# A change to a kernel

A Trainium2 kernel in raw Bass. Each change is traced through the code before it is run; then its result is given, and at the end why.

## The inputs

From the reference program:

~~~python
kernel_name = 'mk_perceiver_d4_seqx_r4_5959c8'
~~~

The reference program's inputs, by name, type and shape:

~~~text
x: float32 [16, 64, 256]
ctx_1024: float32 [16, 1601, 256]
mask_BxSxS2_bk0: bool [16, 64, 1601]
L0_xattn_w_q: float32 [256, 256]
L0_xattn_w_k: float32 [256, 256]
L0_xattn_w_v: float32 [256, 256]
L0_xattn_w_o: float32 [256, 256]
L0_attn_Wq: float32 [4, 256, 256]
L0_attn_bq: float32 [4, 256]
L0_attn_Wk: float32 [4, 256, 256]
L0_attn_bk: float32 [4, 256]
L0_attn_Wv: float32 [4, 256, 256]
L0_attn_bv: float32 [4, 256]
L0_attn_Wo: float32 [4, 256, 256]
L0_attn_bo: float32 [4, 256]
L0_attn_W1: float32 [4, 256, 1024]
L0_attn_b1: float32 [4, 1024]
L0_attn_W2: float32 [4, 1024, 256]
L0_attn_b2: float32 [4, 256]
L0_attn_ln1_s: float32 [4, 256]
L0_attn_ln1_b: float32 [4, 256]
L0_attn_ln2_s: float32 [4, 256]
L0_attn_ln2_b: float32 [4, 256]
L0_attn_lnf_s: float32 [256]
L0_attn_lnf_b: float32 [256]
L0_ffn_gate_w: float32 [8, 256]
L0_ffn_W1: float32 [8, 256, 256]
L0_ffn_b1: float32 [8, 256]
L0_ffn_W2: float32 [8, 256, 256]
L0_ffn_b2: float32 [8, 256]
L1_xattn_Wq: float32 [256, 256]
L1_xattn_Wk: float32 [256, 256]
L1_xattn_Wv: float32 [256, 256]
L1_xattn_gru_wih: float32 [768, 256]
L1_xattn_gru_whh: float32 [768, 256]
L1_xattn_gru_bih: float32 [768]
L1_xattn_gru_bhh: float32 [768]
L1_xattn_slot_norm_w: float32 [256]
L1_xattn_input_norm_w: float32 [256]
L1_attn_w_qkv: float32 [768, 256]
L1_attn_b_qkv: float32 [768]
L1_attn_w_o: float32 [256, 256]
L1_attn_b_o: float32 [256]
L1_ffn_integration_weight: float32 [256]
L1_ffn_mu: float32 [256]
L1_ffn_router_w1: float32 [256, 64]
L1_ffn_router_b1: float32 [64]
L1_ffn_router_w2: float32 [64, 8]
L1_ffn_router_b2: float32 [8]
L1_ffn_halt_w1: float32 [256, 64]
L1_ffn_halt_b1: float32 [64]
L1_ffn_halt_w2: float32 [64, 1]
L1_ffn_halt_b2: float32 [1]
L1_ffn_expert_w1: float32 [8, 512, 64]
L1_ffn_expert_b1: float32 [8, 64]
L1_ffn_expert_w2: float32 [8, 64, 768]
L1_ffn_expert_b2: float32 [8, 768]
L1_ffn_shared_w1: float32 [512, 64]
L1_ffn_shared_b1: float32 [64]
L1_ffn_shared_w2: float32 [64, 768]
L1_ffn_shared_b2: float32 [768]
L1_ffn_shared_weight: float32 []
L1_ffn_refine_w1: float32 [256, 512]
L1_ffn_refine_b1: float32 [512]
L1_ffn_refine_w2: float32 [512, 256]
L1_ffn_refine_b2: float32 [256]
L2_xattn_Wq: float32 [256, 256]
L2_xattn_Wkv: float32 [512, 256]
L2_xattn_Wo: float32 [256, 256]
L2_xattn_nbias: float32 [1]
L2_attn_Wq: float32 [256, 256]
L2_attn_bq: float32 [256]
L2_attn_Wk: float32 [256, 256]
L2_attn_bk: float32 [256]
L2_attn_Wv: float32 [256, 256]
L2_attn_bv: float32 [256]
L2_attn_Wo: float32 [256, 256]
L2_attn_bo: float32 [256]
L2_attn_projection: float32 [16, 64, 16]
L2_ffn_gate_w: float32 [16, 256]
L2_ffn_expert_bias: float32 [16]
L2_ffn_w_gate: float32 [16, 256, 256]
L2_ffn_w_up: float32 [16, 256, 256]
L2_ffn_w_down: float32 [16, 256, 256]
L2_ffn_shared_gate_w: float32 [256, 256]
L2_ffn_shared_up_w: float32 [256, 256]
L2_ffn_shared_down_w: float32 [256, 256]
L3_xattn_Wq: float32 [256, 256]
L3_xattn_bq: float32 [256]
L3_xattn_Wk: float32 [256, 256]
L3_xattn_bk: float32 [256]
L3_xattn_Wv: float32 [256, 256]
L3_xattn_bv: float32 [256]
L3_attn_W_attn: float32 [768, 256]
L3_attn_b_attn: float32 [768]
L3_attn_W_proj: float32 [256, 256]
L3_attn_b_proj: float32 [256]
L3_attn_rel_emb: float32 [32, 16]
L3_ffn_weight_q: int8 [256, 256]
L3_ffn_weight_scale: float32 [256]
L3_ffn_bias: float32 [256]
~~~

## The kernel

This version passes the check below. Parts that the changes do not touch are left out, as marked.

~~~python
from contextlib import ExitStack, contextmanager
import numpy as np
import concourse.bass as bass
from concourse import mybir
F32 = mybir.dt.float32
BF16 = mybir.dt.bfloat16
U8 = mybir.dt.uint8
I8 = mybir.dt.int8
I32 = mybir.dt.int32
U32 = mybir.dt.uint32
ACT = mybir.ActivationFunctionType
ALU = mybir.AluOpType
AX = mybir.AxisListType.X
P = 128
B = 16
S = 64
D = 256
KT = D // P
T = B * S // P
# ... lines 20 to 32 left out
def signals(nc, stage, names):
    held = [nc.alloc_semaphore(f"{stage}_{n}") for n in names.split()]
    yield held
    nc.clear_and_free_semaphores(held)
    nc.all_engine_barrier()
class Steps:
    def __init__(self, eng, sem):
        self.eng, self.sem, self.n = eng, sem, 0
    def done(self, ins):
        self.n += 1
        ins.then_inc(self.sem, 1)
    def wait(self):
        self.eng.wait_ge(self.sem, self.n)
# ... lines 46 to 56 left out
def layernorm(nc, env, stage, src, nat, dst_T, loads=()):
    HALF = T // 2
    with signals(nc, stage, "loaded own stats std shift_ready rows_act rows_dve turned act_out "
# ... lines 60 to 62 left out
        with nc.Block() as block:
            @block.sync
            def _(sp):
                load_all(sp, loads, loaded)
            @block.vector
            def _(dve):
# ... lines 69 to 72 left out
                def aggregate(half):
                    steps.wait()
                    for t in range(HALF * half, HALF * (half + 1)):
                        nc.vector.bn_aggr(env.mv[:, t, :], env.bn[:, t, :]).then_inc(stats, 1)
                def invert(half):
                    ts = slice(HALF * half, HALF * (half + 1))
                    dve.wait_ge(std_ready, half + 1)
# ... lines 80 to 85 left out
                nc.vector.scalar_tensor_tensor(
                    out=env.shift[:, :], in0=env.mv[:, 0:HALF, 0], scalar=-1.0,
                    in1=env.rstd[:, 0:HALF], op0=ALU.mult, op1=ALU.mult).then_inc(shift_ready, 1)
# ... lines 89 to 95 left out
                for half in range(2 if dst_T is not None else 0):
                    dve.wait_ge(turned, 2 * half + 2)
# ... lines 98 to 100 left out
            def _(act):
                def deviations(half):
                    ts = slice(HALF * half, HALF * (half + 1))
                    act.wait_ge(stats, HALF * (half + 1))
                    nc.scalar.activation(env.std[:, ts], env.mv[:, ts, 1], ACT.Sqrt,
                                         bias=env.eps5[:, 0:1]).then_inc(std_ready, 1)
# ... lines 107 to 114 left out
                for half in range(2 if dst_T is not None else 0):
                    act.wait_ge(turned, 2 * half + 1)
                    nc.scalar.copy(dst_T[:, 0, half * NH:(half + 1) * NH],
                                   env.ps[:, 2 * half, :]).then_inc(act_out, 1)
            @block.tensor
            def _(pe):
                for t in range(T if dst_T is not None else 0):
                    half, at = t // HALF, t % HALF * P
                    if half == 0:
                        pe.wait_ge(rows_act, t + 1)
                    else:
                        pe.wait_ge(rows_dve, t - HALF + 1)
                    for f in range(KT):
                        last = nc.tensor.transpose(env.ps[:, 2 * half + f, at:at + P],
                                                   nat[:, t, f * P:(f + 1) * P], env.ident)
                        if t % HALF == HALF - 1:
                            last.then_inc(turned, 1)
def turn_rows(nc, env, stage, nat, dst_T, loads=()):
    with signals(nc, stage, "loaded turned act_out dve_out") as (loaded, turned, act_out, dve_out):
        with nc.Block() as block:
            @block.sync
            def _(sp):
                load_all(sp, loads, loaded)
            @block.tensor
            def _(pe):
                for half in range(2):
                    for f in range(KT):
                        for t in range(4):
                            last = nc.tensor.transpose(
                                env.ps[:, 2 * half + f, t * P:(t + 1) * P],
                                nat[:, 4 * half + t, f * P:(f + 1) * P], env.ident)
                        last.then_inc(turned, 1)
            @block.vector
            def _(dve):
                for half in range(2):
                    dve.wait_ge(turned, 2 * half + 2)
                    nc.vector.tensor_copy(dst_T[:, 1, half * NH:(half + 1) * NH],
                                          env.ps[:, 2 * half + 1, :]).then_inc(dve_out, 1)
            @block.scalar
            def _(act):
                for half in range(2):
                    act.wait_ge(turned, 2 * half + 1)
                    nc.scalar.copy(dst_T[:, 0, half * NH:(half + 1) * NH],
                                   env.ps[:, 2 * half, :]).then_inc(act_out, 1)
def add_turned(nc, env, stage, src_T, dst):
    with signals(nc, stage, "turned added") as (turned, added):
        with nc.Block() as block:
            @block.tensor
            def _(pe):
                for t in range(T):
                    for f in range(KT):
                        last = nc.tensor.transpose(env.ps[:, t, f * P:(f + 1) * P],
                                                   src_T[:, f, t * P:(t + 1) * P], env.ident)
                    last.then_inc(turned, 1)
            @block.vector
            def _(dve):
                for t in range(T):
                    dve.wait_ge(turned, t + 1)
                    nc.vector.tensor_tensor(dst[:, t, :], dst[:, t, :], env.ps[:, t, 0:D],
                                            ALU.add).then_inc(added, 1)
def linear_T(nc, env, stage, parts, loads=()):
    groups = []
    for in_T, w, out_T, bias, func in parts:
# ... lines 178 to 186 left out
    with signals(nc, stage, "loaded product act_out dve_out") as (
            loaded, product, act_out, dve_out):
        with nc.Block() as block:
            @block.sync
            def _(sp):
                load_all(sp, loads, loaded)
            @block.tensor
            def _(pe):
                for g, (in_T, w, out_T, bias, func, m, rows, c) in enumerate(groups):
                    if g >= 8:
                        if on_act[g - 8]:
                            pe.wait_ge(act_out, act_before[g - 7])
# ... lines 199 to 208 left out
            def _(act):
                for g, (in_T, w, out_T, bias, func, m, rows, c) in enumerate(groups):
                    if not on_act[g]:
                        continue
                    act.wait_ge(product, g + 1)
                    kind = {None: ACT.Identity, "relu": ACT.Relu, "gelu": ACT.Gelu}[func]
                    nc.scalar.activation(
                        out_T[0:rows, m, c * NH:(c + 1) * NH], env.ps[0:rows, g % 8, :], kind,
                        bias=bias[0:rows, m:m + 1] if bias is not None else env.zero[0:rows, 0:1],
                    ).then_inc(act_out, 1)
# ... lines 219 to 234 left out
def linear_rows(nc, env, stage, in_T, parts, loads=()):
# ... lines 236 to 239 left out
            def _(sp):
                load_all(sp, loads, loaded)
            @block.tensor
            def _(pe):
                for g, (t, w, bias, dst) in enumerate(groups):
                    if g >= 8:
                        pe.wait_ge(taken, g - 7)
                    kts = w.shape[1]
                    for k in range(kts):
                        last = nc.tensor.matmul(env.ps[:, g % 8, 0:D], in_T[:, k, t * P:(t + 1) * P],
                                                w[:, k, :], start=(k == 0), stop=(k == kts - 1))
                    last.then_inc(product, 1)
            @block.vector
            def _(dve):
                for g, (t, w, bias, dst) in enumerate(groups):
                    out, put = dst(t), env.ps[:, g % 8, 0:D]
                    if len(out.shape) == 3:
                        put, bias = (x.rearrange("p (a b) -> p a b", a=out.shape[1])
                                     for x in (put, bias))
                    dve.wait_ge(product, g + 1)
                    nc.vector.tensor_tensor(out, put, bias, ALU.add).then_inc(taken, 1)
def project_add(nc, env, stage, act_T, w, bias, dst, loads=(), also=None, scale=None):
    kts = w.shape[1]
    with signals(nc, stage, "loaded own product added") as (
            loaded, own, product, added):
        with nc.Block() as block:
            @block.sync
            def _(sp):
                load_all(sp, loads, loaded)
            @block.tensor
            def _(pe):
                for t in range(T):
                    for k in range(kts):
                        last = nc.tensor.matmul(env.ps[:, t, 0:D], act_T[:, k, t * P:(t + 1) * P],
                                                w[:, k, :], start=(k == 0), stop=(k == kts - 1))
                    last.then_inc(product, 1)
            @block.vector
            def _(dve):
# ... lines 278 to 281 left out
                for t in range(T):
# ... lines 283 to 296 left out
                    nc.vector.tensor_tensor(dst[:, t, :], dst[:, t, :], put,
                                            ALU.add).then_inc(added, 1)
# ... lines 299 to 308 left out
        for after, item in extra_ups + extra_downs:
# ... lines 310 to 327 left out
def run_experts(nc, env, stage, plan, w_in, w_out, bias, hid_T, weigh, loads_in, loads_out,
# ... lines 329 to 331 left out
    with signals(nc, stage, "in_even in_odd out_even out_odd product silu hidden down added "
                 + names) as sems:
        in_even, in_odd, out_even, out_odd, product, silu, hidden, down, added = sems[0:9]
        own = sems[9:]
        in_sem, out_sem = (in_even, in_odd), (out_even, out_odd)
        number = {e: i for i, e in enumerate(order)}
        with nc.Block() as block:
# ... lines 339 to 352 left out
            def _(pool):
                pool_part(pool, own)
            @block.tensor
            def _(pe):
                for item in plan.seq:
# ... lines 358 to 374 left out
                    elif kind == "down":
# ... lines 376 to 379 left out
                        for j, t in enumerate(plan.tiles(item)):
                            if plan.down_at[item] >= 2 and j % 2 == 0:
                                pe.wait_ge(added, plan.down_count(item, j) - 7)
# ... lines 383 to 410 left out
            def _(dve):
                for item in plan.seq:
# ... lines 413 to 422 left out
                    elif kind in ("down", "bias"):
                        for j, t in enumerate(plan.tiles(item)):
                            if j % 2 == 0:
                                dve.wait_ge(down, plan.down_count(item, j + 1))
                            if plan.added_before(item, j):
                                dve.wait_ge(added, plan.added_before(item, j))
                            nc.vector.scalar_tensor_tensor(
# ... lines 430 to 432 left out
                                op1=ALU.add).then_inc(added, 1)
# ... lines 434 to 439 left out
def l0_xattn(nc, env, d):
    mem, sb = scoped(nc, "x0")
    with mem:
        wk, wv = (sb(n, [P, KT, D]) for n in ("wk", "wv"))
        wo = sb("wo", [P, 4, D])
        with ExitStack() as inner:
# ... lines 446 to 454 left out
                    def _(dve):
                        nc.vector.memset(wo[:, :, :], 0.0).then_inc(cleared, 1)
            layernorm(nc, env, "x0_ln", env.x, env.h, env.h_T, loads=[
# ... lines 458 to 469 left out
def l0_attn(nc, env, d):
# ... lines 471 to 473 left out
    HALF = T // 2
    with mem:
# ... lines 476 to 478 left out
        ln1, ln2 = sb("ln1", [P, 2, KT]), sb("ln2", [P, 2, KT])
        bq, b1 = sb("bq", [P, KT]), sb("b1", [P, FT])
        bk, bv, bo, b2 = (sb(n, [P, D]) for n in ("bk", "bv", "bo", "b2"))
        pos, lnf = sb("pos", [P, D]), sb("lnf", [P, 2, D])
# ... lines 483 to 489 left out
        layer_loads = [(wq[:, :, :], lambda i: wview(d["L0_attn_Wq"][i])),
# ... lines 491 to 495 left out
                       (ln1[:, 0, :], lambda i: d["L0_attn_ln1_s"][i]),
                       (ln1[:, 1, :], lambda i: d["L0_attn_ln1_b"][i])]
# ... lines 498 to 500 left out
                      (ln2[:, 1, :], lambda i: d["L0_attn_ln2_b"][i]),
                      (b1[:, :], lambda i: d["L0_attn_b1"][i]),
                      (w1[:, :, :], lambda i: wview(d["L0_attn_W1"][i])),
                      (b2[:, :], lambda i: d["L0_attn_b2"][i].partition_broadcast(P)),
                      (w2[:, :, :], lambda i: wview(d["L0_attn_W2"][i]))]
        layernorm(nc, env, "e0_in", env.x, env.h, None, loads=[
            (pos[:, :], d["pos"]),
# ... lines 508 to 515 stand in the diff
                    steps = Steps(dve, own)
                    for t in range(T):
                        nc.vector.scalar_tensor_tensor(
                            out=y[:, t, :], in0=env.h[:, t, :], scalar=float(D) ** 0.5,
                            in1=pos[:, :], op0=ALU.mult, op1=ALU.add).then_inc(y_set, 1)
                    for t in range(HALF):
                        dve.wait_ge(y_set, t + 1)
                        steps.done(nc.vector.bn_stats(env.bn[:, t, :], y[:, t, :]))
                    steps.wait()
                    for t in range(HALF):
                        nc.vector.bn_aggr(env.mv[:, t, :], env.bn[:, t, :]).then_inc(stats, 1)
                    dve.wait_ge(std_ready, 1)
                    steps.done(nc.vector.reciprocal(env.rstd[:, 0:HALF], env.std[:, 0:HALF]))
                    steps.wait()
                    for t in range(HALF):
                        nc.vector.tensor_scalar(
                            env.h[:, t, :], y[:, t, :], env.mv[:, t, 0:1],
                            env.rstd[:, t:t + 1], ALU.subtract, ALU.mult
                        ).then_inc(rows_ready, 1)
                @block.scalar
                def _(act):
                    act.wait_ge(stats, HALF)
                    nc.scalar.activation(env.std[:, 0:HALF], env.mv[:, 0:HALF, 1], ACT.Sqrt,
                                         bias=env.eps5[:, 0:1]).then_inc(std_ready, 1)
                    for f in range(KT):
                        act.wait_ge(turned, f + 1)
                        nc.scalar.activation(
                            env.h_T[:, f, 0:NH], env.ps[:, f, :], ACT.Identity,
                            scale=ln1[:, 0, f:f + 1], bias=ln1[:, 1, f:f + 1]
                        ).then_inc(act_out, 1)
                @block.tensor
                def _(pe):
                    pe.wait_ge(rows_ready, HALF)
                    for f in range(KT):
                        for t in range(HALF):
                            last = nc.tensor.transpose(
                                env.ps[:, f, t * P:(t + 1) * P], env.h[:, t, f * P:(f + 1) * P],
                                env.ident)
                        last.then_inc(turned, 1)
                @block.gpsimd
                def _(pool):
                    nc.gpsimd.memset(v_own[:, :, :, :, :], 0.0).then_inc(zeroed, 1)
                    pool.wait_ge(zeroed, 1)
# ... lines 559 to 564 stand in the diff
                work += [("norm1", 1, f, "act") for f in range(KT)]
            work += [("query", c, m, "act") for m in range(KT)]
            work += [("key_value", t, 0, "dve") for t in range(c * HALF, (c + 1) * HALF)]
        def states(c):
            return [("state", t, f, "dve") for t in range(c * HALF, (c + 1) * HALF)
                    for f in range(KT)]
        def nums_dens(c):
            return [(kind, c, f, engine) for f in range(KT)
# ... lines 573 to 580 left out
        work += turned_ups(1) + [("norm1", 0, f, "act") for f in range(KT)] + rows_of("down", 1)
        at = {w[0:3]: g for g, w in enumerate(work)}
        def taken_by(engine, kind, i, j=0):
# ... lines 584 to 587 left out
        with nc.Fori(0, 4) as i:
            with signals(nc, "e0_layer", "late next own stats std rows_ready product act_out "
                         "dve_out k_in q_exped k_exped k_positive k_ready q_ready scaled "
                         "y_biased") as (
                    late, next_in, own, stats, std_ready, rows_ready, product, act_out, dve_out,
                    k_in, q_exped, k_exped, k_positive, k_ready, q_ready, scaled,
                    y_biased):
                with nc.Block() as block:
                    @block.sync
                    def _(sp):
                        for dst, src in late_loads:
                            sp.dma_start(dst, src(i)).then_inc(late, 16)
                        sp.wait_ge(product, at["key_value", T - 1, 0] + 1)
                        sp.wait_ge(act_out, taken_by("act", "query", 1, KT - 1))
                        sp.wait_ge(dve_out, taken_by("dve", "key_value", T - 1))
                        for dst, src in layer_loads:
                            sp.dma_start(dst, src((i + 1) % 4)).then_inc(next_in, 16)
                        sp.wait_ge(late, 16 * len(late_loads))
                        sp.wait_ge(next_in, 16 * len(layer_loads))
                    @block.gpsimd
                    def _(pool):
                        pool.wait_ge(late, 16 * len(late_loads))
                        for norm, bias in ((0, bo), (1, b2)):
                            for c in range(2):
                                pool.wait_ge(rows_ready, HALF * (normed[2, c] if norm else 1))
                                ts = slice(c * HALF, (c + 1) * HALF)
                                nc.gpsimd.tensor_tensor(
                                    y[:, ts, :], y[:, ts, :],
                                    bias[:, :].unsqueeze(1).broadcast_to([P, HALF, D]),
                                    ALU.add).then_inc(y_biased, 1)
                    @block.tensor
                    def _(pe):
                        for g, (kind, a, j, _) in enumerate(work):
                            put = env.ps[:, g % 8, :]
                            if g >= 8:
                                before = work[g - 8]
                                if before[3] == "act":
                                    pe.wait_ge(act_out, taken_by("act", *before[0:3]))
                                else:
                                    pe.wait_ge(dve_out, taken_by("dve", *before[0:3]))
                            if kind in ("norm1", "norm2"):
                                pe.wait_ge(rows_ready, HALF * normed[int(kind[-1]), a])
# ... lines 630 to 633 left out
                            elif kind == "query":
                                if a:
                                    pe.wait_ge(act_out, taken_by("act", "norm1", 1, KT - 1))
# ... lines 637 to 653 left out
                            elif kind == "den":
                                pe.wait_ge(scaled, a + 1)
# ... lines 656 to 673 left out
                            elif kind == "up":
                                pe.wait_ge(act_out, taken_by("act", "norm2", a, KT - 1))
# ... lines 676 to 680 left out
                            else:
                                pe.wait_ge(act_out, taken_by("act", "up", a // HALF, FT - 1))
# ... lines 683 to 689 left out
                    def _(act):
                        def deviations(norm, c):
                            act.wait_ge(stats, HALF * normed[norm, c])
                            nc.scalar.activation(env.std[:, c * HALF:(c + 1) * HALF],
                                                 env.mv[:, c * HALF:(c + 1) * HALF, 1], ACT.Sqrt,
                                                 bias=env.eps5[:, 0:1]).then_inc(std_ready, 1)
                        def turned(kind, c, affine):
                            for f in range(KT):
                                act.wait_ge(product, at[kind, c, f] + 1)
                                nc.scalar.activation(
                                    env.h_T[:, f, c * NH:(c + 1) * NH], bank(kind, c, f),
                                    ACT.Identity, scale=affine[:, 0, f:f + 1],
                                    bias=affine[:, 1, f:f + 1]).then_inc(act_out, 1)
                        def dens(c):
                            for f in range(KT):
# ... lines 705 to 707 left out
                                nc.scalar.activation(den_T[:, f, :], bank("den", c, f),
                                                     ACT.Identity, bias=env.eps6[:, 0:1]
                                                     ).then_inc(act_out, 1)
                        def hidden(c):
                            if c:
                                act.wait_ge(product, at["down", HALF - 1, 0] + 1)
                            for m in range(FT):
                                if c and m == FT // 2 + 1:
                                    deviations(1, 0)
                                act.wait_ge(product, at["up", c, m] + 1)
                                nc.scalar.activation(hid_T[:, m, :], bank("up", c, m), ACT.Relu,
# ... lines 719 to 726 stand in the diff
                                act.wait_ge(product, at["query", c, m] + 1)
                                nc.scalar.activation(qe_T[:, m, cols], put, ACT.Exp,
# ... lines 729 to 734 stand in the diff
                            act.wait_ge(k_exped, c + 1)
                            nc.scalar.activation(k_nat[:, ts, :], k_nat[:, ts, :], ACT.Relu
                                                 ).then_inc(k_positive, 1)
                        nc.scalar.activation(env.shift[:, 0:1], env.eps5[:, 0:1], ACT.Sqrt)
                        dens(0)
                        dens(1)
                        act.wait_ge(late, 16 * len(late_loads))
                        deviations(2, 0)
                        turned("norm2", 0, ln2)
                        hidden(0)
                        deviations(2, 1)
                        turned("norm2", 1, ln2)
                        hidden(1)
                        act.wait_ge(next_in, 16 * len(layer_loads))
                        turned("norm1", 0, ln1)
                    @block.vector
                    def _(dve):
                        steps = Steps(dve, own)
                        def normalise(norm, c):
                            ts = range(c * HALF, (c + 1) * HALF)
                            for t in ts:
                                steps.done(nc.vector.bn_stats(env.bn[:, t, :], y[:, t, :]))
                            steps.wait()
                            for t in ts:
                                nc.vector.bn_aggr(env.mv[:, t, :], env.bn[:, t, :]
                                                  ).then_inc(stats, 1)
                            dve.wait_ge(std_ready, normed[norm, c])
                            half = slice(c * HALF, (c + 1) * HALF)
                            steps.done(nc.vector.reciprocal(env.rstd[:, half], env.std[:, half]))
                            steps.wait()
                            for t in ts:
                                nc.vector.tensor_scalar(
                                    env.h[:, t, :], y[:, t, :], env.mv[:, t, 0:1],
                                    env.rstd[:, t:t + 1], ALU.subtract, ALU.mult
                                ).then_inc(rows_ready, 1)
# ... lines 770 to 783 left out
                        def elu(c):
                            cols = slice(c * NH, (c + 1) * NH)
                            dve.wait_ge(act_out, taken_by("act", "query", c, KT - 1))
# ... lines 787 to 791 left out
                            ts = slice(c * HALF, (c + 1) * HALF)
# ... lines 793 to 797 left out
                        def take_states(c):
                            if c:
                                dve.wait_ge(product, at["num", 0, KT - 1] + 1)
                            for t in range(c * HALF, (c + 1) * HALF):
                                for f in range(KT):
# ... lines 803 to 808 left out
                                    nc.vector.tensor_tensor(
                                        kv_bd[:, u:u + 2, f, :], put[:, :, 0:P],
                                        env.same_head.unsqueeze(1).broadcast_to([P, 2, P]),
# ... lines 812 to 815 left out
                            for f in range(KT):
                                ins = nc.vector.tensor_tensor(
                                    qe_T[:, f, cols].rearrange("p (u s) -> p u s", s=S),
                                    q_T[:, f, cols].rearrange("p (u s) -> p u s", s=S),
                                    ksum[:, f, :].unsqueeze(2).broadcast_to([P, 2 * HALF, S]),
                                    ALU.mult)
                                steps.done(ins) if f == 0 else ins.then_inc(scaled, 1)
                        def attention(c):
                            for f in range(KT):
                                dve.wait_ge(act_out, taken_by("act", "den", c, f))
                                steps.done(nc.vector.reciprocal(den_T[:, f, :], den_T[:, f, :]))
# ... lines 827 to 845 left out
                        attention(0)
                        take_states(1)
                        add_rows("out", 0)
                        normalise(2, 0)
                        attention(1)
                        add_rows("out", 1)
                        normalise(2, 1)
# ... lines 853 to 874 stand in the diff
    steps.wait()
    for t in range(T):
        steps.done(nc.vector.max_index(i8[:, t, :], m8[:, t, :], probs[:, t, :]))
    steps.done(nc.vector.tensor_copy(weights, m8[:, :, 0:2]))
    steps.wait()
    steps.done(nc.vector.tensor_copy(i_f[:, :, :], i8[:, :, 0:2]))
    steps.wait()
    for k in range(2):
        steps.done(nc.vector.tensor_tensor(
            chosen[:, :, k, :], env.iota8.unsqueeze(1).broadcast_to([P, T, experts]),
            i_f[:, :, k:k + 1].broadcast_to([P, T, experts]), ALU.is_equal))
    steps.wait()
def row_softmax(nc, dve, logits, top, total, n, exped, shifted, steps):
    steps.done(nc.vector.tensor_reduce(top, logits, AX, ALU.max))
    steps.wait()
    nc.vector.tensor_tensor(logits, logits, top.unsqueeze(2).broadcast_to([P, T, n]),
                            ALU.subtract).then_inc(shifted, 1)
# ... lines 892 to 894 left out
    steps.done(nc.vector.reciprocal(total, total))
    steps.wait()
    steps.done(nc.vector.tensor_tensor(logits, logits, total.unsqueeze(2).broadcast_to([P, T, n]),
                                       ALU.mult))
    steps.wait()
def l0_ffn(nc, env, d):
    E = 8
    CAP = int(1.25 * N / E)
    env.l1 = next_inputs = L1Inputs(nc, env, d)
    mem, sb = scoped(nc, "f0")
    with mem:
# ... lines 906 to 913 left out
        both, tmp = sb("both", [P, T, E]), sb("tmp", [P, T, E])
        hid_T, comb_T = sb("hid_T", [P, KT, N]), sb("comb_T", [E, N])
        ps = env.ps
        layernorm(nc, env, "f0_ln", env.x, env.h, env.h_T, loads=[
# ... lines 918 to 934 left out
        def pe_part(pe, item, own, product, hidden, down, added):
            logits, steps_in, shifted, exped, picked, counted, weighed = own
# ... lines 937 to 961 left out
            elif item in BIAS:
                pe.wait_ge(hidden, plan.group(TURN, 1) + 1)
                for j, t in enumerate(plan.tiles(item)):
                    if j % 2 == 0:
                        pe.wait_ge(added, plan.down_count(item, j) - 7)
# ... lines 967 to 969 left out
        def act_part(act, item, own, product, hidden):
            logits, steps_in, shifted, exped, picked, counted, weighed = own
            if item == ("up", 0, 0):
                act.wait_ge(shifted, 1)
# ... lines 974 to 979 left out
        def dve_part(dve, item, own):
            logits, steps_in, shifted, exped, picked, counted, weighed = own
# ... lines 982 to 1022 left out
        self.both = sb("both", [P, 2 * 2 * CT * S])
# ... lines 1024 to 1061 left out
def l1_xattn(nc, env, d):
# ... lines 1063 to 1068 left out
    UNITS = [(b, c, range(PER * c, min(PER * (c + 1), CT))) for c in range(2) for b in range(2)]
# ... lines 1070 to 1084 left out
        at = 8 * (g + 1) + sum(counts[:k])
        return [c for c in range(at, at + counts[k]) if c < 2 * B]
    given = env.l1
    whh, norm, gb, both = given.whh, given.norm, given.gb, given.both
# ... lines 1089 to 1093 left out
    with given.mem:
        with mem:
# ... lines 1096 to 1105 left out
            std, rs = sb("std", [P, P]), sb("rs", [P, P])
# ... lines 1107 to 1129 left out
                    def _(pool):
                        nc.gpsimd.memset(ssq[:, :, CT - 1], 0.0).then_inc(ssq_cleared, 1)
# ... lines 1132 to 1179 left out
            with signals(nc, "s1", l1_turns) as (
# ... lines 1181 to 1222 left out
                with nc.Block() as block:
# ... lines 1224 to 1346 left out
                    def _(act):
# ... lines 1348 to 1364 left out
                        def prepare(h):
                            act.wait_ge(ssq_done, h + 1)
                            nc.scalar.activation(std[:, :], ps[:, 7, 0:P], ACT.Sqrt, scale=1.0 / D,
                                                 bias=env.eps6[:, 0:1]).then_inc(std_ready, 1)
# ... lines 1369 to 1378 left out
                        def exponentials(h):
                            lane = h % LANES
                            for u, (b, c, tiles) in enumerate(UNITS):
                                act.wait_ge(shifted, NU * h + u + 1)
# ... lines 1383 to 1430 left out
                    def _(dve):
# ... lines 1432 to 1448 left out
                        def finish_prepare(h):
                            lane = h % LANES
                            dve.wait_ge(std_ready, h + 1)
# ... lines 1452 to 1478 left out
                        def shift(h, u):
                            lane = h % LANES
                            b, c, tiles = UNITS[u]
                            ts = slice(tiles[0], tiles[-1] + 1)
# ... lines 1483 to 1488 left out
                            nc.vector.scalar_tensor_tensor(
                                out=less[lane][:, b, ts], in0=top[lane][:, b, ts], scalar=-1.0,
                                in1=rs_s[lane][:, b, ts], op0=ALU.mult, op1=ALU.mult
                                ).then_inc(shifted, 1)
                        def weigh(h, u):
                            lane = h % LANES
                            b, c, tiles = UNITS[u]
                            ts = slice(tiles[0], tiles[-1] + 1)
# ... lines 1497 to 1584 left out
def self_attention(nc, env, stage, w, b_col, b_rows, wo, scale, bias, also, sb):
    HALF = T // 2
# ... lines 1587 to 1601 left out
    with signals(nc, stage, "own bias_ready product act_taken dve_taken cleared v_taken based "
# ... lines 1603 to 1605 left out
        with nc.Block() as block:
# ... lines 1607 to 1624 left out
            def _(pe):
# ... lines 1626 to 1660 left out
                def turn(n):
# ... lines 1662 to 1664 left out
                    for m in range(KT):
# ... lines 1666 to 1670 left out
                        last.then_inc(turned, 1)
# ... lines 1672 to 1825 left out
        self.order, self.at = [], {}
        self.filled, self.by_act, self.by_dve = [0], [0], [0]
    def add(self, slot, parts, by_act, by_dve):
        self.at[slot] = len(self.order)
# ... lines 1830 to 1915 left out
        for it in range(ITERS):
# ... lines 1917 to 1939 left out
                def _(dve):
                    nc.vector.memset(eb2[:, :], 0.0).then_inc(pads, 1)
                    nc.vector.memset(sw2[HD:P, :], 0.0).then_inc(pads, 1)
                    nc.vector.memset(chosen_T[:, :, :], 0.0).then_inc(pads, 1)
                    nc.vector.memset(sh_T[HD:P, :], 0.0).then_inc(pads, 1)
                    dve.wait_ge(pads, 4)
                    nc.vector.memset(sh_T[HD:HD + 1, :], 1.0).then_inc(pads, 1)
                @block.sync
                def _(sp):
                    for dst, src in first:
                        sp.dma_start(dst, src).then_inc(first_in, 16)
                    sp.wait_ge(pads, 2)
                    for dst, src in later:
                        sp.dma_start(dst, src).then_inc(later_in, 16)
# ... lines 1954 to 2274 left out
def sparse_context(nc, env, stage, d, ctx_T, q_T, att, w_k, w_v, nb, sb):
    UNITS = [list(range(t, min(t + 2, CT))) for t in range(0, CT, 2)]
# ... lines 2277 to 2293 left out
        steps = [[("k", row, u), ("v", row, u)] for u in range(NU)]
# ... lines 2295 to 2325 left out
    with signals(nc, stage, names) as (
# ... lines 2327 to 2329 left out
        with nc.Block() as block:
# ... lines 2331 to 2496 left out
            def _(dve):
                steps = Steps(dve, own)
                def take_values(f):
                    _, row, g = f
                    bank, r = filler_bank(number[f]), row % 2
                    ts, keys = UNITS[g], unit_keys(g)[-1][2]
# ... lines 2503 to 2510 left out
                def mask(row, u):
                    n, ts = units_before(row, u), UNITS[u]
# ... lines 2513 to 2556 left out
def softmax_context(nc, env, stage, d, ctx_T, q_T, att, top_bc, w_k, w_v, sc, sb):
    UNITS = [list(range(t, min(t + 2, CT))) for t in range(0, CT, 2)]
# ... lines 2559 to 2608 left out
        at, n = CHUNKS[g // KT]
# ... lines 2610 to 2617 left out
    with signals(nc, stage, names) as (
# ... lines 2619 to 2629 left out
        with nc.Block() as block:
            @block.sync
            def _(sp):
                for row in range(1, B):
                    if row > 1:
                        sp.wait_ge(k_done, (row - 1) * KG)
                        sp.wait_ge(v_done, (row - 1) * VG)
                    sp.dma_start(ctx_T[row % 2][:, :, :], wview(d["ctx_T"][row])
                                 ).then_inc(ctx_in[row % 2], 16)
                for r in range(2):
                    sp.wait_ge(ctx_in[r], 16 * ((B - 1 + r) // 2))
# ... lines 2641 to 2851 left out
            def _(dve):
                steps = Steps(dve, own)
                def take_values(f):
                    _, row, g = f
                    ts, keys = UNITS[g], unit_keys(g)[-1][2]
# ... lines 2857 to 2969 left out
            def _(pe):
                for t in range(T):
                    for k, rows in enumerate(blocks):
                        last = nc.tensor.matmul(env.ps[:, t, 0:D], rows[:, t * P:(t + 1) * P],
                                                w[:, k, :], start=(k == 0),
                                                stop=(k == len(blocks) - 1))
                    last.then_inc(product, 1)
            @block.vector
            def _(dve):
                for t in range(T):
                    dve.wait_ge(product, t + 1)
                    nc.vector.tensor_tensor(dst[:, t, :], dst[:, t, :], env.ps[:, t, 0:D], ALU.add
                                            ).then_inc(added, 1)
# ... lines 2983 to 2996 left out
                    def _(dve):
                        nc.vector.memset(wo[:, :, :], 0.0).then_inc(cleared, 1)
# ... lines 2999 to 3007 left out
                    def _(dve):
                        nc.vector.tensor_scalar(nb[:, 1:2], nb[:, 0:1], -float(DH) ** 0.5, None,
                                                ALU.mult).then_inc(ready, 1)
# ... lines 3011 to 3046 left out
                def _(pool):
                    for half in range(KT):
                        nc.gpsimd.tensor_tensor(
                            proj[:, half, :, :], proj[:, half, :, :],
                            env.head_of.unsqueeze(2).broadcast_to([P, HPT, F]),
                            ALU.mult).then_inc(placed, 1)
                    nc.gpsimd.memset(v_aug[:, :, :, 2 * DH:2 * DH + 1], 1.0).then_inc(placed, 1)
                @block.scalar
                def _(act):
                    for n in range(2):
                        act.wait_ge(summed, n + 1)
                        nc.scalar.activation(ssq[:, n, :], ssq[:, n, :], ACT.Sqrt,
                                             bias=env.zero[:, 0:1]).then_inc(std_ready, 1)
# ... lines 3060 to 3105 left out
                def _(dve):
                    for g in range(0, len(groups), 2):
                        dve.wait_ge(product, g + 1)
                        nc.vector.tensor_scalar(target(*groups[g]), ps[:, g % 8, :], 0.0, 0.1,
                                                ALU.max, ALU.add).then_inc(dve_out, 1)
                @block.scalar
                def _(act):
                    for g in range(1, len(groups), 2):
                        act.wait_ge(product, g + 1)
                        nc.scalar.activation(target(*groups[g]), ps[:, g % 8, :], ACT.Relu
                                             ).then_inc(act_high, 1)
                        act.wait_ge(act_high, g // 2 + 1)
                        nc.scalar.add(target(*groups[g]), target(*groups[g]), env.tenth
                                      ).then_inc(act_out, 1)
# ... lines 3120 to 3195 left out
    env.l3 = next_inputs = L3Inputs(nc, env, d)
    mem, sb = scoped(nc, "f2")
    with mem:
        gate, bias = sb("gate", [P, KT, E]), sb("bias", [P, E])
# ... lines 3200 to 3340 left out
                    def _(sp):
                        for n in range(RING, T):
                            sp.wait_ge(u_done, n - RING + 1)
                            for b in range(2):
                                given.load_columns(sp, n, b)
                            for b in range(2):
                                given.load_rows(sp, n, b)
                    @block.gpsimd
                    def _(pool):
                        nc.gpsimd.tensor_tensor(
                            env.x[:, :, :], env.x[:, :, :],
                            given.bv[:, :].unsqueeze(1).broadcast_to([P, T, D]), ALU.add
                            ).then_inc(based, 1)
# ... lines 3354 to 3527 left out
        bias = sb("bias", [P, 4, KT * 2 * S])
# ... lines 3529 to 3541 left out
                def _(pool):
                    nc.gpsimd.memset(rel_bd[:, :, :], 0.0).then_inc(zeroed, 1)
                @block.sync
                def _(sp):
                    sp.wait_ge(zeroed, 1)
                    for r in range(4):
                        sp.dma_start(rel_bd[r * NB:(r + 1) * NB, r, :],
                                     d["L3_attn_rel_emb"]).then_inc(table, 16)
                @block.tensor
                def _(pe):
                    pe.wait_ge(table, 4 * 16)
                    for g in range(S // 4):
                        last = nc.tensor.matmul(ps[:, g // 8, (g % 8) * 4 * H:(g % 8 + 1) * 4 * H],
                                                onehot[:, g, :], rel_bd[:, :, :], start=True,
                                                stop=True)
                    last.then_inc(product, 1)
# ... lines 3558 to 3581 left out
        wscale, bias = sb("wscale", [P, D]), sb("bias", [P, D])
# ... lines 3583 to 3595 left out
                def _(act):
                    nc.scalar.copy(w16[:, :, :], w8[:, :, :].bitcast(I8)).then_inc(cast, 1)
                    nc.scalar.copy(ident16[:, :], env.ident).then_inc(cast, 1)
                    for t in range(T):
                        act.wait_ge(turned, t + 1)
                        nc.scalar.copy(x_T[:, :, t * P:(t + 1) * P],
                                       ps[:, t % 2, :].bitcast(BF16)[:, 0:2 * P].rearrange(
                                           "p (k n) -> p k n", k=KT)).then_inc(x_out, 1)
# ... lines 3604 to 3687 left out
    at, where, arrays = 0, {}, []
# ... lines 3689 to 3697 left out
        env = Env()
        env.x = sb("x", [P, T, D])
        env.h = sb("h", [P, T, D])
        env.h_T = sb("h_T", [P, KT, N])
        env.rows = sb("rows", [P, T, D])
        env.bn, env.mv = sb("bn", [P, T, 6]), sb("mv", [P, T, 2])
        env.std, env.rstd = sb("std", [P, T]), sb("rstd", [P, T])
        env.shift = sb("shift", [P, T // 2])
        consts = sb("consts", [P, d["consts"].shape[1]])
        env.ident = consts[:, where["ident"][0]:where["ident"][1]]
        env.ones = consts[:, where["ones"][0]:where["ones"][1]]
        env.same_head = consts[:, where["same_head"][0]:where["same_head"][1]]
        env.own_head = consts[:, where["own_head"][0]:where["own_head"][1]]
        env.den_rows = consts[:, where["den_rows"][0]:where["den_rows"][1]]
        env.head_of = consts[:, where["head_of"][0]:where["head_of"][1]]
        env.excluded = consts[:, where["excluded"][0]:where["excluded"][1]]
        env.parity = consts[:, where["parity"][0]:where["parity"][1]]
        env.iota8 = consts[:, where["iota8"][0]:where["iota8"][1]]
        env.valid_last = consts[:, where["valid_last"][0]:where["valid_last"][1]]
        env.cross = consts[:, where["cross"][0]:where["cross"][1]]
        env.which_head = consts[:, where["which_head"][0]:where["which_head"][1]]
        env.tenth = consts[:, where["tenth"][0]:where["tenth"][1]]
        env.block_of = consts[:, where["block_of"][0]:where["block_of"][1]]
        env.zero = consts[:, where["zero"][0]:where["zero"][1]]
        env.eps5 = consts[:, where["eps5"][0]:where["eps5"][1]]
        env.eps6 = consts[:, where["eps6"][0]:where["eps6"][1]]
        env.ps = mem.enter_context(nc.psum_tensor("ps", [P, 8, NH], F32))
# ... lines 3725 to 3727 left out
                def _(sp):
                    sp.dma_start(env.x[:, :, :], d["x"].rearrange("(t b) s n -> (b s) t n", b=2)
                                 ).then_inc(x_in, 16)
                    sp.dma_start(consts[:, :], d["consts"]).then_inc(consts_in, 16)
                    sp.wait_ge(x_in, 16)
                    sp.wait_ge(consts_in, 16)
# ... lines 3734 to 3738 left out
                def _(sp):
                    sp.dma_start(out.rearrange("(t b) s n -> (b s) t n", b=2), env.x[:, :, :]
                                 ).then_inc(stored, 16)
                    sp.wait_ge(stored, 16)
# ... lines 3743 to 3782 left out
    for new, one, shared in (("L2_w_gate", "L2_ffn_w_gate", "L2_ffn_shared_gate_w"),
                             ("L2_w_up", "L2_ffn_w_up", "L2_ffn_shared_up_w"),
                             ("L2_w_down", "L2_ffn_w_down", "L2_ffn_shared_down_w")):
        both = np.concatenate([a.pop(one), a.pop(shared)[None]], 0)
# ... lines 3787 to 3800 left out
    at = np.arange(P)
    seen = (at[:, None] // S == at[None, :] // S) & (at[None, :] % S <= at[:, None] % S)
# ... lines 3803 to 3823 left out
~~~

## The check

Each version is built for the chip and then run in the instruction-level simulator with its race detector on. The run must end, and the outputs must be finite and agree with the reference within bounds. A version can fail by a data race, a semaphore race, a deadlock, NaN or inf, wrong values, a read of memory that it has not written, or a refusal by the build. The simulator fills memory that was never written with NaN and refuses most reads of bytes that still belong to an earlier tile. The race detector takes semaphore waits and drains, with what follows from them, as order. Queue order serves between TensorE's matmuls and transposes, except in the row-tile case below; on another engine it does not order a compute instruction's write after an earlier compute instruction's read, whatever the distance. It also counts as data races, when nothing orders them, two engines on one PSUM bank and 32-partition quadrant, reads included; two matmuls from different row tiles of one tiling mode into one bank and quadrant; and two Pool instructions in which different Q7 cores both read or both write the same 16 partitions, the cores being counted from each operand's start partition. A wait on an engine's compute instruction covers its earlier compute instructions. Most reads of SBUF or PSUM bytes last written under another tensor's name are refused, padding included.

## Change 1, to the kernel above

~~~diff
--- before.py
+++ after.py
@@ -508,8 +508,8 @@
             (lnf[:, 0, :], d["L0_attn_lnf_s"].partition_broadcast(P)),
             (lnf[:, 1, :], d["L0_attn_lnf_b"].partition_broadcast(P))]
             + [(dst, src(0)) for dst, src in layer_loads])
-        with signals(nc, "e0_pos", "zeroed y_set own stats std rows_ready turned act_out") as (
-                zeroed, y_set, own, stats, std_ready, rows_ready, turned, act_out):
+        with signals(nc, "e0_pos", "shifted zeroed y_set own stats std rows_ready turned act_out") as (
+                shifted, zeroed, y_set, own, stats, std_ready, rows_ready, turned, act_out):
             with nc.Block() as block:
                 @block.vector
                 def _(dve):
@@ -559,6 +559,10 @@
                     for b in range(2):
                         nc.gpsimd.memset(v_own[b * S:(b + 1) * S, :, :, b, P:P + 1], 1.0
                                          ).then_inc(zeroed, 1)
+                    nc.gpsimd.tensor_tensor(
+                        env.x[:, :, :], env.x[:, :, :],
+                        lnf[:, 1, :].unsqueeze(1).broadcast_to([P, T, D]), ALU.add
+                    ).then_inc(shifted, 1)
         work = []
         for c in range(2):
             if c:
@@ -719,8 +723,6 @@
                                                      bias=b1[:, m:m + 1]).then_inc(act_out, 1)
                         deviations(1, 1)
                         for c in range(2):
-                            if c:
-                                turned("norm1", 1, ln1)
                             cols, ts = slice(c * NH, (c + 1) * NH), slice(c * HALF, (c + 1) * HALF)
                             for m in range(KT):
                                 put = bank("query", c, m)
@@ -729,6 +731,8 @@
                                                      bias=bq[:, m:m + 1]).then_inc(q_exped, 1)
                                 nc.scalar.activation(q_T[:, m, cols], put, ACT.Relu,
                                                      bias=bq[:, m:m + 1]).then_inc(act_out, 1)
+                            if c == 0:
+                                turned("norm1", 1, ln1)
                             act.wait_ge(k_in, HALF * (c + 1))
                             nc.scalar.activation(env.rows[:, ts, :], k_nat[:, ts, :], ACT.Exp
                                                  ).then_inc(k_exped, 1)
@@ -853,22 +857,43 @@
                         add_rows("down", 0)
                         normalise(1, 0)
                         add_rows("down", 1)
-        layernorm(nc, env, "e0_lnf", y, env.h, None)
-        with signals(nc, "e0_add", "scaled moved added") as (scaled, moved, added):
+        with signals(nc, "e0_lnf", "own stats std centred added") as (
+                own, stats, std_ready, centred, added):
             with nc.Block() as block:
+                @block.scalar
+                def _(act):
+                    act.wait_ge(stats, HALF)
+                    nc.scalar.activation(env.std[:, HALF:T], env.mv[:, HALF:T, 1], ACT.Sqrt,
+                                         bias=env.eps5[:, 0:1]).then_inc(std_ready, 1)
                 @block.vector
                 def _(dve):
-                    for t in range(T):
-                        nc.vector.tensor_tensor(env.h[:, t, :], env.h[:, t, :], lnf[:, 0, :],
-                                                ALU.mult).then_inc(scaled, 1)
-                    for t in range(T):
-                        dve.wait_ge(scaled, t + 1)
-                        nc.vector.tensor_tensor(env.h[:, t, :], env.h[:, t, :], lnf[:, 1, :],
-                                                ALU.add).then_inc(moved, 1)
-                    for t in range(T):
-                        dve.wait_ge(moved, t + 1)
-                        nc.vector.tensor_tensor(env.x[:, t, :], env.x[:, t, :], env.h[:, t, :],
-                                                ALU.add).then_inc(added, 1)
+                    steps = Steps(dve, own)
+                    def scaled_rows(c):
+                        ts = range(c * HALF, (c + 1) * HALF)
+                        for t in ts:
+                            nc.vector.scalar_tensor_tensor(
+                                out=env.h[:, t, :], in0=y[:, t, :], scalar=env.mv[:, t, 0:1],
+                                in1=lnf[:, 0, :], op0=ALU.subtract, op1=ALU.mult
+                            ).then_inc(centred, 1)
+                        if c:
+                            dve.wait_ge(std_ready, 1)
+                            steps.done(nc.vector.reciprocal(env.rstd[:, HALF:T],
+                                                            env.std[:, HALF:T]))
+                            steps.wait()
+                        for t in ts:
+                            dve.wait_ge(centred, t + 1)
+                            nc.vector.scalar_tensor_tensor(
+                                out=env.x[:, t, :], in0=env.h[:, t, :],
+                                scalar=env.rstd[:, t:t + 1], in1=env.x[:, t, :], op0=ALU.mult,
+                                op1=ALU.add).then_inc(added, 1)
+                    for t in range(HALF, T):
+                        steps.done(nc.vector.bn_stats(env.bn[:, t, :], y[:, t, :]))
+                    steps.wait()
+                    for t in range(HALF, T):
+                        nc.vector.bn_aggr(env.mv[:, t, :], env.bn[:, t, :]).then_inc(stats, 1)
+                    scaled_rows(0)
+                    dve.wait_ge(stats, HALF)
+                    scaled_rows(1)
 def top2(nc, env, dve, probs, experts, weights, chosen, m8, i8, i_f, steps):
     for t in range(T):
         steps.done(nc.vector.max(m8[:, t, :], probs[:, t, :]))
~~~

### Trace

1. The diff, hunk by hunk.
- Hunk 1: adds a semaphore `shifted` to stage `e0_pos`, nine in all.
- Hunk 2: a Pool `tensor_tensor` in `e0_pos` adds `lnf[:, 1, :]`, broadcast to [P, T, D], into `env.x` in place and increments `shifted`.
- Hunks 3 and 4: on ScalarE, `turned("norm1", 1, ln1)` moves from the start of trip c=1 to trip c=0, between the query activations and `act.wait_ge(k_in, ...)`. It touches `product`, `act_out`, `env.h_T[:, f, NH:2*NH]` and the PSUM banks of ("norm1", 1, f).
- Hunk 5: the `e0_lnf` layernorm and stage `e0_add` become one stage with `own stats std centred added`. It touches `env.bn`, `env.mv`, `env.std`, `env.rstd`, `env.h`, `env.x`, `y` and `lnf[:, 0, :]`.
Constants: T = 16·64/128 = 8, HALF = 4, KT = 2.

2. The Pool add. Both tensors are SBUF fp32 and start at partition 0, so each Q7 core keeps to its own 16 partitions. `lnf` is loaded in the `loads` of `e0_in`; the body of `load_all` is left out, but `pos` comes through the same list and the stage ends in `all_engine_barrier`. Does anything in `e0_pos` touch `env.x`? VectorE uses `env.h`, `y`, `pos` and the statistics, TensorE `env.h`, ScalarE `env.h_T`. The preceding Pool memsets write `v_own`, which is disjoint. No printed line of the layer loop reads `env.x`; the residual there is `y`, so the early add is not seen before hunk 5.

3. Is `shifted` cleared while its increment is in flight? Nothing waits on it before `clear_and_free_semaphores(held)`. The same holds for the last `zeroed` increments, for `act_out` in `e0_pos` and for `added` in `add_turned`. What the exit of `nc.Block()` emits is not printed. The new semaphore therefore adds no kind of exposure that the stage's own closing sequence does not already have to cover, and the printed lines give no fault here.

4. Does the move change the order of `act_out` increments? Before: query(0) ×2, then norm1(1) ×2 at the start of c=1, then query(1) ×2. The Exp and Relu on `k_nat` in between increment `k_exped` and `k_positive` only. After: query(0) gives 1, 2; norm1(1) gives 3, 4; query(1) gives 5, 6. The sequence is the same, so every `taken_by("act", ...)` count keeps its meaning.

5. Can ScalarE now block VectorE's or TensorE's path? The work list begins:
- g=0,1 query(0); g=2..5 key_value t=0..3
- g=6,7 norm1(1); g=8,9 query(1); g=10..13 key_value t=4..7
Lines before the `norm1` append are partly in the diff and show only `if c:`, which agrees. ScalarE now waits for `product` ≥ 7 and ≥ 8 before it gives `k_exped` and `k_positive` for c=0. TensorE reaches g=6 after `pe.wait_ge(rows_ready, HALF * normed[1, 1])`. Those rows come from VectorE's `normalise(1, 1)`, which needs `std_ready` from `deviations(1, 1)`, ScalarE's first call, ahead of the loop. The Pool line `HALF * (normed[2, c] if norm else 1)` makes 4 the first batch of `rows_ready`, consistent with `normalise(1, 1)` being the first normalisation of the trip. A cycle needs VectorE to wait on `k_positive` before that call. The start of the VectorE sequence (lines 827 to 845) is left out. g<8 has no bank-reuse wait, so the printed waits close no cycle.

6. Which order came with the old `k_in` wait ahead of `turned`? `turned` writes `env.h_T` columns NH..2·NH. Trip c=0's query and key_value t=0..3 read columns below 512 = NH. The second half was last read in the previous trip, behind the stage barrier, and its next readers wait at `taken_by("act", "norm1", 1, KT - 1)` = 4. PSUM: ScalarE reads banks 6 and 7 after `product` ≥ 7, 8, while VectorE reads banks 2..5. TensorE refills banks 6, 7 at g=14, 15 behind `act_out` ≥ 3, 4. No two engines meet on a bank.

7. Are the statistics of tiles 0..3 current? The new stage does not recompute `mv[:, 0:4]` or `rstd[:, 0:4]`. The loop's tail is `add_rows("down", 0)`, `normalise(1, 0)`, `add_rows("down", 1)`, run on every trip including i=3, with `deviations(1, 0)` using `eps5`. After that call `y[:, 0:4]` could still change through the Pool bias add. The `b2` add for c=0 waits on `HALF * normed[2, 0]`, and the next layer's norm already depends on it landing before `normalise(1, 0)`; the wait on `y_biased` is in `add_rows`, left out. `normalise(2, 1)` and `deviations(2, 1)` write columns 4..7 only. So `mv` and `rstd` of tiles 0..3 describe the final `y`, under the same tensor names.

8. The new VectorE stream, by hand.
- `bn_stats` t=4..7: `own` 1..4, `steps.wait()` at 4, then `bn_aggr` ×4: `stats` 1..4.
- ScalarE waits for `stats` ≥ 4, reads `mv[:, 4:8, 1]`, writes `std[:, 4:8]`, and `std_ready` becomes 1.
- `scaled_rows(0)`: h[t] for t=0..3, `centred` 1..4; each x update waits for `centred` ≥ t+1.
- `dve.wait_ge(stats, HALF)` covers `mv[:, 4:8]` before its use as a pointer scalar.
- `scaled_rows(1)`: `centred` 5..8; wait `std_ready` ≥ 1; reciprocal, `own` 5, wait at 5; then waits for `centred` ≥ 5..8.
The Trainium skill's page "VectorE: DVE Perf Modes" warns that a statistic written by one Vector instruction is read stale by the next without a semaphore; each such pair here has a wait. Every semaphore has one incrementing engine and every count is reached. Each `env.x[:, t, :]` is read and written by a single instruction.

9. Operands and values. Both `scalar_tensor_tensor` forms have two SBUF inputs and a pointer scalar, all fp32 from partition 0. The result is ((y − mean)·s)·rstd + (x + b), against the old ((y − mean)·rstd)·s + b + x; only fp32 rounding differs. The removed blocks take their waits with them, along with writes to `env.shift` and the normalised `env.h`. The printed `layernorm` rewrites both on its next call, and `l0_ffn` opens with one. No memory is added.

10. Weighing. No fault follows from the printed lines. The open points are the unprinted VectorE order in step 5 and the unwaited `shifted` in step 3. The riskiest new access is the reuse of `env.mv[:, 0:4]` and `env.rstd[:, 0:4]`, closed by `normalise(1, 0)` at the end of the last trip and the barrier in `signals`. The version should pass.

Verdict before the run: it passes the check (chance of passing: 80 in 100).

### Result

The version failed with a data race.

~~~text
RaceCondition: Serialization hazard (Pool instruction with Q7 core 0 writing SBUF partitions 64-79 then Pool instruction with Q7 core 4 writing SBUF partitions 64-79): the earlier instruction is Pool instruction #146 and engine Pool is only synchronized with Pool instructions through #144 when the current instruction issues; two Q7 cores both reading, or both writing, the same 16 SBUF partitions at the same time can corrupt data and hang the Pool engine (seen on trn2 hardware). Make the Pool engine wait for the earlier instruction's completion before it issues the current one.
Earlier instruction:
I-11009 :  PL Memset out=[dt.float32@e0_v_own_set+264449:[[4128, 64], [258, 16]]] mode=Const constant=1065353216  update:S[e0_pos_zeroed]++1
Current instruction:
I-11010 :  PL TensorTensor out=[dt.float32@x_set:[[2048, 128], [1, 2048]]] in=[dt.float32@x_set:[[2048, 128], [1, 2048]], dt.float32@e0_lnf_set+256:[[512, 128], [0, 8], [1, 256]]] op=AluOpType.add  update:S[e0_pos_shifted]++1
~~~

## Trying a fix

Pool #146, the earlier instruction, is the b = 1 memset of `v_own[b * S:(b + 1) * S, ...]`. Its operand starts at partition 64, so Q7 core 0 writes partitions 64-79. The current instruction is the added `tensor_tensor` on `env.x`. It starts at partition 0, so core 4 writes 64-79. Disjoint tensors do not matter, because the hazard is between cores on the same partitions. The only earlier wait, `pool.wait_ge(zeroed, 1)`, covers the first memset, which fits "through #144". The added `nc.gpsimd.tensor_tensor(` line sets the fault off. Pool must wait for the b = 1 memset before that line. `zeroed` gets 1 from the full memset and 2 from the loop, so the count is 3. No other printed Pool pair without a wait mixes start partitions.

~~~diff
--- before.py
+++ after.py
@@ -560,4 +560,5 @@
                         nc.gpsimd.memset(v_own[b * S:(b + 1) * S, :, :, b, P:P + 1], 1.0
                                          ).then_inc(zeroed, 1)
+                    pool.wait_ge(zeroed, 3)
                     nc.gpsimd.tensor_tensor(
                         env.x[:, :, :], env.x[:, :, :],
~~~

All three memsets must complete before `zeroed` reaches 3, so core 0 has left partitions 64-79 when core 4 starts the add. The count is reachable, since only these memsets increment `zeroed` and none of them waits on the add. The first run stopped in `e0_pos`, so the moved `turned("norm1", 1, ln1)` and the new `e0_lnf` stage are still unproved. The likely remaining risk is VectorE's left-out order around `elu`, though the printed waits point to no cycle. Chance of passing: 88 in 100.

The patched version passed the check.

The patched version passed; it was not run on a chip. The run confirms that waiting for `zeroed` ≥ 3 cures the fault: it is real order between the last memset and the add, and the early add is kept. It gives up only the overlap of the add with the two slice memsets. The try's sentence that no other printed Pool pair without a wait mixes start partitions is false: the two slice memsets start at partitions 0 and 64 with no wait between them. They need none, since they cover partitions 0-63 and 64-127 and share none. No printed line shows another place to mend. The moved `turned` call and the new `e0_lnf` stage passed with it, but no run tested either alone.

## Why change 1 failed

The check states the deciding rule: Pool order alone does not separate two Q7 cores that write the same 16 partitions. The Trainium skill's "GPSIMD Engine Reference" agrees that consecutive Pool instructions do not hold the cores back from each other.

In the kernel before the change the memset at b=1 was the stage's last Pool instruction, so the stage's end followed it.

The trace in hindsight. Step 2 went wrong. It wrote "each Q7 core keeps to its own 16 partitions" about the new instruction alone, then dismissed its neighbours with "The preceding Pool memsets write `v_own`, which is disjoint." It assumed that disjoint bytes suffice between Pool instructions, although the check's Pool rule concerns partitions and cores, not tensors.

The context lines of hunk 2 print the slice `b * S:(b + 1) * S`, directly before an instruction that starts at another partition. Comparing the two starts, and then the one Pool wait with the three increments of `zeroed`, would have shown the gap.

Step 10's "No fault follows from the printed lines" is therefore false. Its open points, the unprinted VectorE order behind the moved `turned("norm1", 1, ln1)` and the unwaited `shifted`, both stand in the patched version, which passed.

To carry over. When a change puts a Pool instruction before or after others, compare the start partitions of their outputs with each other, and those of their inputs with each other: if the partition ranges overlap and the starts differ, so that different cores serve the same partitions, the check requires order between them, by a semaphore wait that covers the earlier instruction or by a drain, even when the tensors are different.
